# Two transformer layers with attention and routed mixture-of-experts feed-forward blocks

A Trainium2 kernel in raw Bass, and a series of changes to it. Each change is traced through the code, then its result is given.

The kernel runs a two-layer transformer on 16 tiles of 128 tokens, and each layer ends in experts to which tokens are routed. Routing scatters every token's row, with its gate and destination index in the last two columns, into expert-sorted slots in DRAM. `experts` then walks these tiles through a ring of four `xs` buffers: the sync engine loads a tile, the tensor engine transposes it and does the up and down matmuls, the scalar and vector engines apply activation, product and gate, and the gpsimd engine scatters the result to `ys`. The `steps` helper unrolls four tiles, loops over most of the rest in groups of four and unrolls the end, with the later stages trailing by one or two tiles. All ordering between engines comes from counted semaphores, where `wait` adds the starting credit of 18 and `wait_scatter` counts 16 per scatter.

## The inputs

The reference program's inputs, by name, type and shape:

~~~text
L0_attn_x: float32 [8, 256, 128]
L0_attn_Wq: float32 [128, 128]
L0_attn_bq: float32 [128]
L0_attn_Wk: float32 [128, 128]
L0_attn_bk: float32 [128]
L0_attn_Wv: float32 [128, 128]
L0_attn_bv: float32 [128]
L0_attn_Wo: float32 [128, 128]
L0_attn_bo: float32 [128]
L0_ffn_gate_w: float32 [8, 128]
L0_ffn_experts_gate_up: float32 [8, 352, 128]
L0_ffn_experts_down: float32 [8, 128, 176]
L0_ffn_shared_gate_w: float32 [352, 128]
L0_ffn_shared_up_w: float32 [352, 128]
L0_ffn_shared_down_w: float32 [128, 352]
L0_ffn_shared_expert_gate_w: float32 [1, 128]
L1_attn_Wq: float32 [128, 1024]
L1_attn_bq: float32 [1024]
L1_attn_Wkv: float32 [128, 256]
L1_attn_bkv: float32 [256]
L1_attn_Wo: float32 [1024, 128]
L1_ffn_wg_red: float32 [16, 128]
L1_ffn_wg: float32 [8, 16]
L1_ffn_w1: float32 [8, 128, 512]
L1_ffn_b1: float32 [8, 512]
L1_ffn_w2: float32 [8, 512, 128]
L1_ffn_b2: float32 [8, 128]
~~~

## The kernel

This version passes the check below. Parts that the changes do not touch are left out, as marked.

~~~python
from contextlib import ExitStack
import concourse.bass as bass
from concourse import mybir
ALU = mybir.AluOpType
ACT = mybir.ActivationFunctionType
AX = mybir.AxisListType
F32 = mybir.dt.float32
BF16 = mybir.dt.bfloat16
F16 = mybir.dt.float16
U32 = mybir.dt.uint32
I32 = mybir.dt.int32
P = 128
B, S = 8, 256
C = S // P
NT = B * C
NTOK = NT * P
EPS_LN = 1e-5
E = 8
CREDIT = 18
H0, D0 = 16, 8
I0 = 176
SI = 352
SJ = 3
K0 = 2
T0 = 40
QPARTS = (0, 0, 1, 0, 1, 2)
KPARTS = (0, 1, 0, 2, 1, 0)
NP0 = len(QPARTS)
MROW = NP0 * D0
VC = 3 * D0 + 1
# ... lines 31 to 35 left out
GD = 16
EPS_NORM = 1e-4
NEG = -3.0e38
DUMP = K0 * NTOK
ROW = P + 2
# ... lines 41 to 47 left out
def build(nc, a, out):
    ctx = ExitStack()
    with ctx:
        sems = []
        def sem(name, software_dma=False):
            s = ctx.enter_context(nc.semaphore(name))
            if not software_dma:
                sems.append(s)
            return s
        def sb(name, shape, dt=F32):
            return ctx.enter_context(nc.sbuf_tensor("sb_" + name, shape, dt))
        def wait(eng, s, count):
            if not isinstance(count, int) or count > 0:
                eng.wait_ge(s, count + CREDIT)
# ... lines 62 to 64 left out
        psum = ctx.enter_context(nc.psum_tensor("psum", [P, 8, 512], F32))
        bank = [psum[:, i, :] for i in range(8)]
        def wait_scatter(eng, s, count):
            if not isinstance(count, int) or count > 0:
                eng.wait_ge(s, count * 16)
        def at(i, n):
            return slice(i, i + n) if isinstance(i, int) else bass.ds(i, n)
# ... lines 72 to 113 left out
        HG = 4
# ... lines 115 to 138 left out
        qk_scr = nc.dram_tensor("qk_scr", [B, P, 3, 2, S], BF16, kind="Internal").ap()
        slots = [nc.dram_tensor(f"slots{n}", [t * P, ROW], F32, kind="Internal").ap() for n, t in ((0, T0), (1, T1))]
        ys = [nc.dram_tensor(f"ys{n}", [DUMP + T0 * P, P], F32, kind="Internal").ap() for n in range(2)]
        parts = {n: [] for n in ("sync", "scalar", "vector", "gpsimd", "tensor")}
        def on(engine):
            def add(f):
                parts[engine].append(f)
                return f
            return add
# ... lines 148 to 156 left out
            def link(self, eng, ins):
                self.inc(ins)
                self.sync(eng)
# ... lines 160 to 196 left out
        def _(sp):
# ... lines 198 to 212 left out
            sp.dma_start(w_gu0[:, :, :], a["gu0"]).then_inc(s_exp0, 16)
            sp.dma_start(w_dn0[:, :, 0, :], a["down0"][:, 0:P, :].rearrange("e i n -> i e n")).then_inc(s_exp0, 16)
            sp.dma_start(w_dn0[0:I0 - P, :, 1, :], a["down0"][:, P:I0, :].rearrange("e i n -> i e n")).then_inc(s_exp0, 16)
        N_W0, N_SHARED, N_EXP0 = 9, 4, 3
        @on("sync")
        def _(sp):
            for dst, name in ((w_q1[:, :], "Wq1"), (w_kv1[:, :], "Wkv1"), (w_red1[:, :], "red1"), (wg1[:, :], "wg1")):
                sp.dma_start(dst, a[name]).then_inc(s_w1, 16)
            with nc.allow_non_contiguous_dma(reason="a few bias columns"):
                sp.dma_start(b_q1[:, :], a["bq1"].rearrange("(h p) -> p h", p=P)).then_inc(s_w1, 16)
                sp.dma_start(b_kv1[:, :], a["bkv1"].rearrange("(h p) -> p h", p=P)).then_inc(s_w1, 16)
            sp.dma_start(w_o1[:, :, :], a["Wo1"].rearrange("(h p) n -> p h n", p=P)).then_inc(s_w1, 16)
# ... lines 225 to 227 left out
        def layer_stats(n):
            @on("vector")
            def _(v):
# ... lines 231 to 239 left out
                dve.sync(v)
                v.tensor_scalar(rvar[:, :], mv[:, :, 1], EPS_LN, None, ALU.add).then_inc(s_var, 1)
                wait(v, s_std, n + 1)
                dve.link(v, v.reciprocal(rstd[:, :], rtmp[:, :]))
# ... lines 244 to 249 left out
            def _(s):
                wait(s, s_var, n + 1)
                s.activation(rtmp[:, :], rvar[:, :], ACT.Sqrt).then_inc(s_std, 1)
# ... lines 253 to 278 left out
        def _(sp):
            wait(sp, s_pad_rows, 1)
            n = T0 // 4
            for dst, t in ((slots[0], T0), (slots[1], T1)):
                rows = dst.rearrange("(p t) r -> p t r", p=P)
                for j in range(0, t, n):
                    m = min(n, t - j)
                    sp.dma_start(rows[:, j:j + m, :], pad_rows[:, 0:m, :]).then_inc(s_slot_init, 16)
        N_ZERO = 4 + 3
        @on("sync")
        def _(sp):
            wait_dma(sp, s_slot_init, N_ZERO)
            wait_dma(sp, s_const, 1)
            for dst, t in ((slots[0], T0), (slots[1], T1)):
                rows = dst.rearrange("(p t) r -> p t r", p=P)
                with nc.allow_non_contiguous_dma(reason="one word of a padding row"):
                    sp.dma_start(rows[:, :, ROW - 1:ROW], cst("dump")[:, 0:t].unsqueeze(2)).then_inc(s_slot_init, 16)
        N_INIT = N_ZERO + 2
# ... lines 297 to 314 left out
        B_T, B_QK, B_V, B_D = bank[0], bank[1], bank[2], bank[3]
        B_G = (bank[4], bank[5])
# ... lines 317 to 326 left out
        def _(v):
# ... lines 328 to 365 left out
            def hidden(v, b, k, j):
# ... lines 367 to 369 left out
                wait(v, s_sg, n + 1)
                v.tensor_tensor(hid_s[k][:, j, :], silu_s[buf][:, :], B_G[buf][:, S:2 * S], ALU.mult).then_inc(s_hs, 1)
            pairs(v, dve, 10, step)
        @on("gpsimd")
        def _(g):
            def step(b, k, half):
                wait(g, s_xn, b + 1)
                tiles = at(b * C, C)
                g.tensor_copy(xr[:, tiles, 0:P], xn[k][:, :, :]).then_inc(s_xr, 1)
            pairs(g, None, 0, step)
        @on("scalar")
        def _(s):
            def evacuate_xT(b, k):
                wait(s, s_tx, b + 1)
                wait(s, s_dn, b - 1)
                s.copy(xT[k][:, :], B_T[:, 0:S]).then_inc(s_xT, 1)
            evacuate_xT(0, 0)
            def silu(b, k, j):
# ... lines 388 to 391 left out
            def step(b, k, half):
                wait(s, s_q32, b + 1)
                wait_dma(s, s_qst[k], half)
                s.copy(qp[k][:, 0, :], qk32[:, :]).then_inc(s_qh, 1)
                if not is_last(b):
                    evacuate_xT(b + 1, 1 - k)
                silu(b, k, 0)
                wait(s, s_r1, b + 1)
                s.copy(qp[k][:, 1, :], qkr[:, :]).then_inc(s_qm, 1)
                silu(b, k, 1)
                silu(b, k, 2)
# ... lines 403 to 444 left out
        def _(sp):
            def step(b, k, half):
                wait(sp, s_ql, b + 1)
                sp.dma_start(qk_scr[b].rearrange("p t z s -> p (t z s)"), qp[k][:, :, :].rearrange("p t s -> p (t s)")).then_inc(s_qst[k], 16)
            pairs(sp, None, 0, step)
# ... lines 450 to 472 left out
        def routing(n, picks, T):
            B_RANK, B_TOT, B_CNT = bank[6], bank[7], bank[7][:, 256:256 + E]
            def per_tile(ap):
                return ap.unsqueeze(2).broadcast_to([P, NT, E])
            def per_expert(ap):
                return ap.unsqueeze(1).broadcast_to([P, NT, E])
            @on("vector")
            def _(v):
# ... lines 481 to 483 left out
                dve.sync(v)
                wait(v, s_vp if n == 0 else s_lg, B)
                dve.link(v, v.tensor_reduce(gm[:, :], logits, AX.X, ALU.max))
                v.tensor_tensor(gates[:, :, :], logits, per_tile(gm[:, :]), ALU.subtract).then_inc(s_ex, 1)
                wait(v, s_ex, 2 + 2 * n)
                if n == 0:
                    dve.link(v, v.tensor_scalar(sig[:, :], sig[:, :], 1.0, None, ALU.add))
                    dve.link(v, v.reciprocal(sig[:, :], sig[:, :]))
                dve.link(v, v.tensor_reduce(gm[:, :], gates[:, :, :], AX.X, ALU.add))
                dve.link(v, v.reciprocal(gm[:, :], gm[:, :]))
                dve.link(v, v.tensor_tensor(gates[:, :, :], gates[:, :, :], per_tile(gm[:, :]), ALU.mult))
                src = gates
                for j in range(picks):
                    dve.link(v, v.tensor_reduce(wk[:, j, :], src[:, :, :], AX.X, ALU.max))
                    dve.link(v, v.tensor_tensor(cand[:, :, :], src[:, :, :], per_tile(wk[:, j, :]), ALU.is_equal))
                    dve.link(v, v.tensor_tensor(cand[:, :, :], cand[:, :, :], per_expert(cst("first")), ALU.mult))
                    dve.link(v, v.tensor_reduce(gm[:, :], cand[:, :, :], AX.X, ALU.max))
                    dve.link(v, v.tensor_tensor(pick[j][:, :, :], cand[:, :, :], per_tile(gm[:, :]), ALU.is_equal))
                    if j + 1 < picks:
                        dve.link(v, v.scalar_tensor_tensor(out=g2[:, :, :], in0=pick[j][:, :, :], scalar=-2.0,
                                                           in1=gates[:, :, :], op0=ALU.mult, op1=ALU.add))
                        src = g2
                if picks == 2:
                    ins = v.tensor_tensor(both16[:, :, :], pick[0][:, :, :], pick[1][:, :, :], ALU.add)
                else:
                    ins = v.tensor_copy(both16[:, :, :], pick[0][:, :, :])
                ins.then_inc(s_picked, 1)
# ... lines 511 to 514 left out
                dve.link(v, v.tensor_tensor(stepcmp[:, :, :], counts[:, :].unsqueeze(2).broadcast_to([P, E, NT]),
                                            cst("steps").unsqueeze(1).broadcast_to([P, E, NT]), ALU.is_gt))
                dve.link(v, v.tensor_reduce(ntile[:, :], stepcmp[:, :, :], AX.X, ALU.add))
                dve.link(v, v.tensor_scalar(start_[:, :], ntile[:, :], 0.0, 1.0, ALU.mult, ALU.add))
                dve.link(v, v.tensor_tensor_scan(cum[:, :], start_[:, :], ntile[:, :], 0.0, ALU.mult, ALU.add))
                dve.link(v, v.tensor_tensor(start_[:, :], cum[:, :], ntile[:, :], ALU.subtract))
                dve.link(v, v.tensor_scalar(start_[:, :], start_[:, :], float(P), None, ALU.mult))
                dve.link(v, v.tensor_tensor(g2[:, :, :], bank[6][:, 0:P].rearrange("p (i e) -> p i e", e=E),
                                            per_expert(start_[:, :]), ALU.add))
                for j in range(picks):
                    dve.link(v, v.tensor_tensor(cand[:, :, :], g2[:, :, :], pick[j][:, :, :], ALU.mult))
                    dve.link(v, v.tensor_reduce(posf[:, :], cand[:, :, :], AX.X, ALU.add))
                    dve.link(v, v.tensor_copy(pos[:, j, :], posf[:, :]))
                dve.link(v, v.tensor_tensor(tilecmp[:, 0:T, :],
                                            cst("tiles")[:, 0:T].unsqueeze(2).broadcast_to([P, T, E - 1]),
                                            cum[:, 0:E - 1].unsqueeze(1).broadcast_to([P, T, E - 1]), ALU.is_ge))
                dve.link(v, v.tensor_reduce(tef[:, 0:T], tilecmp[:, 0:T, :], AX.X, ALU.add))
                v.tensor_copy(te[:, 0:T], tef[:, 0:T]).then_inc(s_route, 1)
            @on("scalar")
            def _(s):
                wait(s, s_ex, 1 + 2 * n)
                if n == 0:
                    s.activation(sig[:, :], lg[:, :, E], ACT.Exp, scale=-1.0)
                s.activation(gates[:, :, :], gates[:, :, :], ACT.Exp).then_inc(s_ex, 1)
            @on("tensor")
            def _(t):
                wait(t, s_picked, 1 + 2 * n)
                flat = both16[:, :, :].rearrange("p i e -> p (i e)")
                t.matmul(B_TOT[:, 0:P], flat, ones16[:, :], start=True, stop=True).then_inc(s_ranked, 1)
                t.matmul(B_RANK[:, 0:P], before16[:, :], flat, start=True, stop=False)
                wait(t, s_picked, 2 + 2 * n)
                t.matmul(B_RANK[:, 0:P], tot16[:, :], tile_before16[:, :], start=False, stop=True)
                t.matmul(B_CNT, tot16[:, :], same16[:, :], start=True, stop=True).then_inc(s_ranked, 1)
            @on("gpsimd")
            def _(g):
                wait(g, s_route, n + 1)
                wait_dma(g, s_slot_init, N_INIT)
                for j in range(picks):
                    if j:
                        wait_scatter(g, s_scat[n], NT * j)
                    pool.inc(g.tensor_copy(xr[:, :, P], wk[:, j, :]))
                    pool.inc(g.tensor_copy(xr[:, :, P + 1].bitcast(U32), cst("token")[:, j * NT:(j + 1) * NT].bitcast(U32)))
                    pool.sync(g)
                    for i in range(NT):
                        g.indirect_dma_start(out=slots[n], out_offset=bass.IndirectOffsetOnAxis(ap=pos[:, j, i:i + 1], axis=0),
                                             in_=xr[:, i, :], in_offset=None).then_inc(s_scat[n], 16)
        s_scat = [sem(f"s_scat{n}", software_dma=True) for n in range(2)]
        s_lg = sem("s_lg")
# ... lines 563 to 579 left out
        NG = H0 // HG
        NU = H0 // 2 * C
# ... lines 582 to 596 left out
        B_PV, B_M = bank[6], bank[7]
        s_edge = sem("s_edge")
        @on("vector")
        def _(v):
            wait_dma(v, s_slot_init, N_INIT)
            v.memset(edge[:, :], -1.0).then_inc(s_edge, 1)
            for k in range(2):
                v.memset(stQ[k][:, :, :].rearrange("p h s -> p (h s)").bitcast(F32), 0.0).then_inc(s_edge, 1)
                v.memset(stK[k][:, :, :].rearrange("p h s -> p (h s)").bitcast(F32), 0.0).then_inc(s_edge, 1)
            wait(v, s_edge, 1)
            v.memset(edge[0:3, :], 0.0).then_inc(s_edge, 1)
        @on("sync")
        def _(sp):
            wait(sp, s_edge, 6)
            for k in range(2):
                sp.dma_start(stK[k][MROW:MROW + 3, :, :].rearrange("p h s -> p (h s)"), edge[3:6, :]).then_inc(s_init_st, 16)
            def load(b, k, half):
                wait_dma(sp, s_qst[k], half + 1)
                wait(sp, s_s2, (b - 1) * NG * C)
                z = stQ[k][MROW:MROW + 3, :, :].rearrange("p h s -> p (h s)")
                sp.dma_start(z, edge[0:3, :]).then_inc(s_stk[k], 16)
                src = qk_scr[b].rearrange("(h d) t z s -> t z d h s", d=D0)
                for g in range(NP0):
                    sp.dma_start(stQ[k][g * D0:(g + 1) * D0, :, :], src[QPARTS[g], 0]).then_inc(s_stk[k], 16)
                    sp.dma_start(stK[k][g * D0:(g + 1) * D0, :, :], src[KPARTS[g], 1]).then_inc(s_stk[k], 16)
            def maxima(b, k):
                wait(sp, s_mp, b + 1)
                for t in range(3):
                    for c in range(C):
                        sp.dma_start(stQ[k][MROW + t:MROW + t + 1, :, c * P:(c + 1) * P],
                                     mp[c * H0:(c + 1) * H0, t, :]).then_inc(s_m[k], 16)
            load(0, 0, 0)
            load(1, 1, 0)
            maxima(0, 0)
            def step(b, k, half):
                if is_last(b):
                    return
                maxima(b + 1, 1 - k)
                if not (isinstance(b, int) and b + 2 >= B):
                    load(b + 2, k, half + 1)
            pairs(sp, None, 0, step)
        N_STK, N_M = 1 + 2 * NP0, 3 * C
        UNITS = ((0, 4), (4, 10), (10, 16), (16, 16))
        @on("tensor")
        def _(t):
# ... lines 642 to 681 left out
            def project(b):
                wait(t, s_on, (b + 1) * NG)
                wait(t, s_mp, b + 2 if not is_last(b) else B)
                for sc in range(C):
                    mm = t.transpose(B_M[:, sc * P:(sc + 1) * P], onorm[:, sc, :], ident)
# ... lines 687 to 694 left out
            def step(b, k, half):
                nhalf = half + k
                for g in range(NG):
                    scores(b, k, half, g)
                    if g == 3 and not is_last(b):
                        turn_maxima(b + 1, 1 - k)
                    if not is_last(b):
                        for u in range(*UNITS[g]):
                            scores_max(b + 1, 1 - k, nhalf, u)
                    if g:
                        values(b, g - 1)
                values(b, NG - 1)
                project(b)
            pairs(t, None, 0, step)
        @on("scalar")
        def _(s):
            def step(b, k, half):
                for g in range(NG):
                    for c in range(C):
                        n = (b * NG + g) * C + c
                        wait(s, s_s2, n + 1)
                        wait(s, s_pl, n - 1)
                        s.activation(p32[c][:, :, :].rearrange("p h s -> p (h s)"),
                                     B_S2[c].rearrange("p n s -> p (n s)"), ACT.Exp, scale=SCALE0)
                        wait(s, s_pv, b * NG + g - 1)
                        s.activation(ph[g % 2][c][:, :, :].rearrange("p h s -> p (h s)"),
                                     B_S2[c].rearrange("p n s -> p (n s)"), ACT.Exp, scale=SCALE0).then_inc(s_p, 1)
            pairs(s, None, 0, step)
        @on("vector")
        def _(v):
# ... lines 725 to 743 left out
            def divide(b, g):
                wait(v, s_pv, b * NG + g + 1)
                pv = B_PV[:, 0:C * HG * VC].rearrange("p (n q) -> p n q", q=VC)
                dve.inc(v.tensor_reduce(o8[:, :, :], pv[:, :, 0:3 * D0].rearrange("p n (t d) -> p n d t", t=3), AX.X, ALU.add))
                dve.link(v, v.reciprocal(den[:, :], pv[:, :, 3 * D0]))
                if g == 0:
                    wait(v, s_ot, b)
                for sc in range(C):
                    ins = v.tensor_tensor(
                        onorm[:, sc, g * HG * D0:(g + 1) * HG * D0].rearrange("p (n d) -> p n d", d=D0),
                        o8[:, sc * HG:(sc + 1) * HG, :],
                        den[:, sc * HG:(sc + 1) * HG].unsqueeze(2).broadcast_to([P, HG, D0]), ALU.mult)
                ins.then_inc(s_on, 1)
                wait(v, s_on, b * NG + g + 1)
            for u in range(NU):
                maximum(0, 0, u)
            maxima_parts(0)
            def step(b, k, half):
                for g in range(NG):
                    u0, u1 = UNITS[g]
                    mid = (u0 + u1) // 2
                    if not is_last(b):
                        for u in range(u0, mid):
                            maximum(b + 1, 1 - k, u)
                    low_part(b, g, 0)
                    if g == 3 and not is_last(b):
                        wait_dma(v, s_m[k], (half + 1) * N_M)
                        maxima_parts(b + 1)
                    if not is_last(b):
                        for u in range(mid, u1):
                            maximum(b + 1, 1 - k, u)
                    low_part(b, g, 1)
                    if g:
                        divide(b, g - 1)
                divide(b, NG - 1)
                wait(v, s_ot, b + 1)
                v.tensor_copy(oT[:, :, :].rearrange("p c n -> p (c n)"), B_M[:, 0:C * P]).then_inc(s_oT, 1)
                wait(v, s_wo, b + 1)
                tiles = at(b * C, C)
                v.tensor_tensor(x_sb[:, tiles, :], B_M[:, 0:C * P].rearrange("p (c n) -> p c n", c=C), x_sb[:, tiles, :],
                                ALU.add).then_inc(s_x1, 1)
            pairs(v, dve, 2 * (3 + 2 * NG), step)
        @on("sync")
        def _(sp):
            wait(sp, s_pv, B * NG)
            wait(sp, s_pl, B * NG * C)
            sp.dma_start(w_up1[:, :, :], a["w1"].rearrange("e p n -> p e n")).then_inc(s_exp1, 16)
            for c in range(4):
                sp.dma_start(w_dn1[:, c, :, :], a["w2"].rearrange("e (c p) n -> c p e n", p=P)[c]).then_inc(s_exp1, 16)
            sp.dma_start(b_up1[:, :, :].rearrange("p e n -> p (e n)"), row_bcast(a["b1"])).then_inc(s_exp1, 16)
            sp.dma_start(b_dn1[:, :, :].rearrange("p e n -> p (e n)"), row_bcast(a["b2"])).then_inc(s_exp1, 16)
        xs = [sb(f"xs{r}", [P, ROW]) for r in range(4)]
        xsT = [sb(f"xsT{k}", [P, P]) for k in range(2)]
        act_t = [sb(f"act_t{k}", [P, HID1]) for k in range(2)]
        hid = [sb(f"hid{k}", [P, HID1]) for k in range(2)]
        hidT = [sb(f"hidT{k}", [P, HID1]) for k in range(2)]
        y = [sb(f"y{r}", [P, P]) for r in range(4)]
        y0 = [sb(f"yb{r}", [P, P]) for r in range(2)]
        names = ("tx", "xT", "up", "ac", "hd", "ht", "hT", "dn", "y")
        def experts(n, T):
            q = {m: sem(f"e{n}_{m}") for m in names}
            q_part = sem(f"e{n}_part")
            q_ld = [sem(f"e{n}_ld{r}") for r in range(4)]
            q_sc = [sem(f"e{n}_sc{r}", software_dma=True) for r in range(4)]
            KC = 2 if n == 0 else 4
            B_X, B_G2, B_H, B_Y = bank[0:2], bank[2:4], bank[4:6], bank[6:8]
            def steps(eng, chain, k, step):
                for t in range(0, 4):
                    step(t, t, 0)
                def body(i):
                    for r in range(4):
                        step(i * 4 + 4 + r, r, i + 1)
                if chain is None:
                    with eng.Fori(0, T // 4 - 2) as i:
                        body(i)
                else:
                    chain.loop(eng, T // 4 - 2, k, body)
                for t in range(T - 4, T + 2):
                    step(t, t % 4, t // 4)
            def ring(r, turn, d):
                return (r + d) % 4, turn + (r + d) // 4
            def has(t):
                return not isinstance(t, int) or 0 <= t < T
            @on("sync")
            def _(sp):
                wait_scatter(sp, s_scat[n], NT * (K0 if n == 0 else 1))
                def load(t, r, turn):
                    if has(t):
                        wait_scatter(sp, q_sc[r], turn)
                        sp.dma_start(xs[r][:, :], slots[n][at(t * P, P), :]).then_inc(q_ld[r], 16)
                load(0, 0, 0)
                steps(sp, None, 0, lambda t, r, turn: load(t + 1, *ring(r, turn, 1)))
            def expert(eng, t):
                return nc.values_load(te[0:1, at(t, 1)],
                                      engines=[eng.engine], min_val=0, max_val=E - 1)
            @on("tensor")
            def _(pe):
                wait_dma(pe, s_exp0 if n == 0 else s_exp1, N_EXP0 if n == 0 else N_EXP1)
                wait(pe, s_x1 if n == 0 else s_x2, B)
                def turn_x(t, r, turn):
                    if has(t):
                        wait_dma(pe, q_ld[r], turn + 1)
                        wait(pe, q["xT"], t - 1)
                        pe.transpose(B_X[r % 2][:, 0:P], xs[r][:, 0:P], ident).then_inc(q["tx"], 1)
                def step(t, r, turn):
                    turn_x(t + 1, *ring(r, turn, 1))
                    e = expert(pe, t) if has(t) else None
                    e_down = expert(pe, t - 2) if has(t - 2) else None
                    if has(t):
                        k = r % 2
                        wait(pe, q["xT"], t + 1)
                        wait(pe, q["hd"] if n == 0 else q["ac"], t - 1)
                        if n == 0:
                            pe.matmul(B_G2[k][:, 0:2 * I0], xsT[k][:, :], w_gu0[:, e, :], start=True, stop=True).then_inc(q["up"], 1)
                        else:
                            pe.matmul(B_G2[k][:, :], xsT[k][:, :], w_up1[:, e, :], start=True, stop=True).then_inc(q["up"], 1)
                    if has(t - 1):
                        k = (r - 1) % 2
                        wait(pe, q["hd"], t)
                        wait(pe, q["hT"], t - 2)
                        for j in range(KC):
                            mm = pe.transpose(B_H[k][:, j * P:(j + 1) * P], hid[k][:, j * P:(j + 1) * P], ident)
                        mm.then_inc(q["ht"], 1)
                    if has(t - 2):
                        k = r % 2
                        wait(pe, q["hT"], t - 1)
                        wait(pe, q["y"], t - 3)
                        for j in range(KC):
                            w = w_dn0[:, e_down, j, :] if n == 0 else w_dn1[:, j, e_down, :]
                            mm = pe.matmul(B_Y[k][:, 0:P], hidT[k][:, j * P:(j + 1) * P], w, start=(j == 0), stop=(j == KC - 1))
                        mm.then_inc(q["dn"], 1)
                turn_x(0, 0, 0)
                steps(pe, None, 0, step)
            @on("scalar")
            def _(s):
                def take_x(t, r):
                    if has(t):
                        wait(s, q["tx"], t + 1)
                        wait(s, q["up"], t - 1)
                        s.copy(xsT[r % 2][:, :], B_X[r % 2][:, 0:P]).then_inc(q["xT"], 1)
                def step(t, r, turn):
                    take_x(t + 1, (r + 1) % 4)
                    if has(t):
                        k = r % 2
                        if n == 0:
                            wait(s, q["up"], t + 1)
                            wait(s, q["hd"], t - 1)
                            s.activation(act_t[k][:, 0:I0], B_G2[k][:, 0:I0], ACT.Silu).then_inc(q["ac"], 1)
                        else:
                            wait(s, q["ac"], t + 1)
                            wait(s, q["ht"], t - 1)
                            s.activation(hid[k][:, :], act_t[k][:, :], ACT.Gelu).then_inc(q["hd"], 1)
                    if has(t - 1):
                        k = (r - 1) % 2
                        wait(s, q["ht"], t)
                        wait(s, q["dn"], t - 2)
                        s.copy(hidT[k][:, 0:KC * P], B_H[k][:, 0:KC * P]).then_inc(q["hT"], 1)
                take_x(0, 0)
                steps(s, None, 0, step)
            @on("vector")
            def _(v):
                wait(v, s_route, n + 1)
                if n == 0:
                    for k in range(2):
                        dve.link(v, v.memset(hid[k][:, I0:2 * P], 0.0))
                def step(t, r, turn):
                    e = expert(v, t) if n and has(t) else None
                    e_down = expert(v, t - 2) if n and has(t - 2) else None
                    if has(t):
                        k = r % 2
                        wait(v, q["up"], t + 1)
                        if n == 0:
                            wait(v, q["ac"], t + 1)
                            wait(v, q["ht"], t - 1)
                            v.tensor_tensor(hid[k][:, 0:I0], act_t[k][:, 0:I0], B_G2[k][:, I0:2 * I0], ALU.mult).then_inc(q["hd"], 1)
                        else:
                            wait(v, q["hd"], t - 1)
                            v.tensor_tensor(act_t[k][:, :], B_G2[k][:, :], b_up1[:, e, :], ALU.add).then_inc(q["ac"], 1)
                    if has(t - 2):
                        rr, _ = ring(r, turn, -2)
                        wait(v, q["dn"], t - 1)
                        src = B_Y[r % 2][:, 0:P]
                        if n:
                            dve.link(v, v.tensor_tensor(y0[r % 2][:, :], src, b_dn1[:, e_down, :], ALU.add))
                            src = y0[r % 2][:, :]
                        v.tensor_scalar(y[rr][:, :], src, xs[rr][:, P:P + 1], None, ALU.mult).then_inc(q["y"], 1)
                steps(v, dve, 4 if n else 0, step)
            @on("gpsimd")
            def _(g):
                def step(t, r, turn):
                    if has(t - 2):
                        rr, _ = ring(r, turn, -2)
                        wait(g, q["y"], t - 1)
                        g.sem_inc(q_part, 1)
                        g.indirect_dma_start(out=ys[n], out_offset=bass.IndirectOffsetOnAxis(
                            ap=xs[rr][:, P + 1:P + 2].bitcast(U32), axis=0), in_=y[rr][:, :], in_offset=None).then_inc(q_sc[rr], 16)
                steps(g, None, 0, step)
            return q_sc
        s_x2 = sem("s_x2")
        @on("vector")
        def _(v):
            wide = [P, NT, P]
            dve.sync(v)
            wait(v, s_x1, B)
            dve.link(v, v.tensor_tensor(side[:, :, :], side[:, :, :], sig[:, :].unsqueeze(2).broadcast_to(wide), ALU.mult))
            dve.link(v, v.tensor_tensor(side[:, :, :], side[:, :, :], bo_row[:, :].unsqueeze(1).broadcast_to(wide), ALU.add))
            dve.link(v, v.tensor_tensor(x_sb[:, :, :], x_sb[:, :, :], side[:, :, :], ALU.add))
        s_sc0 = experts(0, T0)
        s_side = sem("s_side")
        @on("sync")
        def _(sp):
            for q in s_sc0:
                wait_scatter(sp, q, T0 // 4)
            for j, dst in ((0, side[:, :, :]), (1, xnT1[:, :].rearrange("p (i d) -> p i d", d=P))):
                sp.dma_start(dst, ys[0][j * NTOK:(j + 1) * NTOK, :].rearrange("(i p) d -> p i d", p=P)).then_inc(s_side, 16)
        @on("vector")
        def _(v):
            wait_dma(v, s_side, 2)
            dve.link(v, v.tensor_tensor(x_sb[:, :, :], x_sb[:, :, :], side[:, :, :], ALU.add))
            dve.link(v, v.tensor_tensor(x_sb[:, :, :], x_sb[:, :, :], xnT1[:, :].rearrange("p (i d) -> p i d", d=P), ALU.add))
        s_xn1 = sem("s_xn1")
        s_xr1 = sem("s_xr1")
        s_tx1 = sem("s_tx1")
        s_xT1 = sem("s_xT1")
        s_xnT = sem("s_xnT")
        s_red = sem("s_red")
        s_redT = sem("s_redT")
        s_lgm = sem("s_lgm")
        s_wg = sem("s_wg")
        s_wgt = sem("s_wgt")
        redT = [bench.take("attention", [S], partitions=GD) for k in range(2)]
        B_RED, B_LG = bank[1], bank[2]
        @on("vector")
        def _(v):
            wait_dma(v, s_w1, N_W1)
            dve.link(v, v.tensor_tensor(wg1s[:, :], wg1[:, :], wg1[:, :], ALU.mult))
            dve.link(v, v.tensor_reduce(wgn[:, 0:1], wg1s[:, :], AX.X, ALU.add))
            v.tensor_scalar(wgn[:, 0:1], wgn[:, 0:1], EPS_NORM * EPS_NORM, None, ALU.max).then_inc(s_wg, 1)
            wait(v, s_wg, 2)
            dve.link(v, v.reciprocal(wgn[:, 1:2], wgn[:, 1:2]))
            for a_, b_ in ((0, 1), (2, 1)):
                dve.link(v, v.tensor_tensor(wgn[:, 2:3], wgn[:, a_:a_ + 1], wgn[:, b_:b_ + 1], ALU.mult))
            dve.link(v, v.tensor_scalar(wgn[:, 2:3], wgn[:, 2:3], -0.5, 1.5, ALU.mult, ALU.add))
            dve.link(v, v.tensor_tensor(wgn[:, 1:2], wgn[:, 1:2], wgn[:, 2:3], ALU.mult))
            v.tensor_scalar(wg1s[:, :], wg1[:, :], wgn[:, 1:2], None, ALU.mult).then_inc(s_wg, 1)
            wait(v, s_wgt, 1)
            v.tensor_copy(wgT[:, :], B_LG[0:GD, 0:E]).then_inc(s_wg, 1)
        @on("scalar")
        def _(s):
            wait(s, s_wg, 1)
            s.activation(wgn[:, 1:2], wgn[:, 0:1], ACT.Sqrt).then_inc(s_wg, 1)
        @on("tensor")
        def _(t):
            wait(t, s_wg, 3)
            for q in s_sc0:
                wait_scatter(t, q, T0 // 4)
            t.transpose(B_LG[0:GD, 0:E], wg1s[:, :], ident[0:E, 0:E]).then_inc(s_wgt, 1)
        layer_stats(1)
        @on("vector")
        def _(v):
            normalise(v, 0, 0, s_xn1)
            def step(b, k, half):
                if not is_last(b):
                    wait(v, s_tx1, b)
                    wait(v, s_xr1, b)
                    normalise(v, b + 1, 1 - k, s_xn1)
                wait(v, s_lgm, b + 1)
                v.tensor_copy(lg[:, at(b * C, C), 0:E], B_LG[:, 0:C * E].rearrange("p (c e) -> p c e", c=C)).then_inc(s_lg, 1)
            pairs(v, None, 0, step)
        @on("gpsimd")
        def _(g):
            wait_scatter(g, s_scat[0], NT * K0)
            def step(b, k, half):
                wait(g, s_xn1, b + 1)
                g.tensor_copy(xr[:, at(b * C, C), 0:P], xn[k][:, :, :]).then_inc(s_xr1, 1)
                wait(g, s_xT1, b + 1)
                g.tensor_copy(xnT1[:, at(b * S, S)], xT[k][:, :]).then_inc(s_xnT, 1)
            pairs(g, None, 0, step)
        @on("scalar")
        def _(s):
            def take_xT(b, k):
                wait(s, s_tx1, b + 1)
                wait(s, s_red, b - 1)
                wait(s, s_xnT, b - 1)
                s.copy(xT[k][:, :], B_T[:, 0:S]).then_inc(s_xT1, 1)
            take_xT(0, 0)
            def step(b, k, half):
                wait(s, s_red, b + 1)
                wait(s, s_lgm, b - 1)
                s.copy(redT[k][:, :], B_RED[0:GD, 0:S]).then_inc(s_redT, 1)
                if not is_last(b):
                    take_xT(b + 1, 1 - k)
            pairs(s, None, 0, step)
        @on("tensor")
        def _(t):
            def turn(b, k):
                wait(t, s_xn1, b + 1)
                wait(t, s_xT1, b)
                for c in range(C):
                    mm = t.transpose(B_T[:, c * P:(c + 1) * P], xn[k][:, c, :], ident)
                mm.then_inc(s_tx1, 1)
            turn(0, 0)
            wait(t, s_wg, 4)
            def step(b, k, half):
                wait(t, s_xT1, b + 1)
                wait(t, s_redT, b)
                t.matmul(B_RED[0:GD, 0:S], w_red1[:, :], xT[k][:, :], start=True, stop=True).then_inc(s_red, 1)
                if not is_last(b):
                    turn(b + 1, 1 - k)
                wait(t, s_redT, b + 1)
                wait(t, s_lg, b)
                for c in range(C):
                    mm = t.matmul(B_LG[:, c * E:(c + 1) * E], redT[k][:, c * P:(c + 1) * P], wgT[:, :], start=True, stop=True)
                mm.then_inc(s_lgm, 1)
            pairs(t, None, 0, step)
# ... lines 1059 to 1073 left out
        LEFT = P + S
# ... lines 1075 to 1083 left out
        oT1 = [bench.take("attention", [H1, S]) for k in range(2)]
        pe_T = cst("pe")
        B_Q, B_S, B_TT, B_O, B_W = bank[0:2], bank[2:4], bank[4:6], bank[6], bank[7]
        TURNS = (slice(0, P), slice(P, 2 * P), slice(2 * P, 3 * P))
        def heads(eng, chain, k_links, stages, extra=()):
            def run(b, k, h, upto):
                for lag, f in stages:
                    hh = h - lag
                    bb, kk = (b, k) if 0 <= hh < H1 else (b - 1, 1 - k)
                    if hh >= H1 or (isinstance(bb, int) and bb < 0):
                        continue
                    hh %= H1
                    f(bb, kk, hh, bb * H1 + hh)
            def step(b, k, half):
                for h in range(H1):
                    run(b, k, h, H1)
                    for where, f in extra:
                        if where == h:
                            f(b, k)
# ... lines 1103 to 1109 left out
        def _(g):
            for b in range(2):
                g.tensor_copy(xb[b][:, :], xnT1[:, b * S:(b + 1) * S]).then_inc(s_xb, 1)
            def step(b, k, half):
                if not (isinstance(b, int) and b + 2 >= B):
                    wait(g, s_kv, b + 1)
                    g.tensor_copy(xb[k][:, :], xnT1[:, at((b + 2) * S, S)]).then_inc(s_xb, 1)
            pairs(g, None, 0, step)
        @on("tensor")
        def _(t):
# ... lines 1120 to 1134 left out
            def scores(b, k, h, H):
# ... lines 1136 to 1142 left out
                t.matmul(o[:, 2 * P:LEFT], ident16[:, :], mask16[:, :], start=False, stop=True).then_inc(s_S, 1)
            def turn(b, k, h, H):
                wait(t, s_Pn, H + 1)
                wait(t, s_PT, H - 1)
# ... lines 1147 to 1155 left out
            def project(b, k):
                wait(t, s_o, (b + 1) * H1)
                wait(t, s_kT, b + 2 if not is_last(b) else B)
                for c in range(C):
                    for h in range(H1):
# ... lines 1161 to 1166 left out
            keys_values(0, 0)
            heads(t, None, 0, ((4, values), (3, turn), (1, scores), (0, queries)), ((5, last_project), (6, next_keys_values)))
            project(B - 1, 1)
        @on("vector")
        def _(v):
            def queries(b, k, h, H):
                wait(v, s_Q, H + 1)
                wait(v, s_S, H - 1)
                v.scalar_tensor_tensor(out=qT[h % 2][:, :], in0=B_Q[h % 2][:, 0:S], scalar=b_q1[:, h:h + 1], in1=pe_T,
                                       op0=ALU.add, op1=ALU.add).then_inc(s_q, 1)
            def maxima(b, k, h, H):
                wait(v, s_S, H + 1)
# ... lines 1179 to 1181 left out
                wait(v, s_P, H - 3)
                v.tensor_scalar(negmax[h % 4][:, :], rowmax[h % 2][:, :], -SCALE1, None, ALU.mult).then_inc(s_nm, 1)
            def divide(b, k, h, H):
                wait(v, s_P, H + 1)
                r = h % 4
                dve.link(v, v.reciprocal(rowsum[r][:, :], rowsum[r][:, :]))
                v.tensor_scalar(prob[r][:, 0:P], prob[r][:, 0:P], rowsum[r][:, 0:1], None, ALU.mult)
                v.tensor_scalar(prob[r][:, P:LEFT], prob[r][:, P:LEFT], rowsum[r][:, 1:2], None, ALU.mult).then_inc(s_Pn, 1)
            def take_T(b, k, h, H):
                wait(v, s_T, H + 1)
                wait(v, s_V, H - 1)
                v.tensor_copy(probT[h % 2][:, :], B_TT[h % 2][:, 0:LEFT]).then_inc(s_PT, 1)
            def keys_values(b, k):
                wait(v, s_kv, b + 1)
                v.scalar_tensor_tensor(out=kT[k][:, :], in0=B_W[:, 0:S], scalar=b_kv1[:, 0:1], in1=pe_T,
                                       op0=ALU.add, op1=ALU.add)
                v.tensor_copy(v1[k][:, :], B_W[:, S:2 * S]).then_inc(s_kT, 1)
            def next_keys_values(b, k):
                if not is_last(b):
                    keys_values(b + 1, 1 - k)
            def add_to_stream(b, k):
                wait(v, s_W, b + 1)
                rows = x_sb[:, at(b * C, C), :]
                v.tensor_tensor(rows, B_W[:, 0:S].rearrange("p (c n) -> p c n", c=C), rows, ALU.add).then_inc(s_x2, 1)
            def last_stream(b, k):
                if not isinstance(b, int) or b > 0:
# ... lines 1208 to 1232 left out
        def _(sp):
            for q in s_sc1:
                wait_scatter(sp, q, T1 // 4)
            for n in range(4):
                sp.dma_start(side[:, n * N4:(n + 1) * N4, :],
                             ys[1][n * N4 * P:(n + 1) * N4 * P, :].rearrange("(i p) d -> p i d", p=P)).then_inc(s_piece[n], 16)
            for n in range(4):
                wait(sp, s_sum, n + 1)
                sp.dma_start(out.rearrange("(i p) d -> p i d", p=P)[:, n * N4:(n + 1) * N4, :],
                             x_sb[:, n * N4:(n + 1) * N4, :]).then_inc(s_out[n], 16)
            for n in range(4):
                wait_dma(sp, s_out[n], 1)
        @on("vector")
        def _(v):
            for n in range(4):
                wait_dma(v, s_piece[n], 1)
                rows = slice(n * N4, (n + 1) * N4)
                v.tensor_tensor(x_sb[:, rows, :], x_sb[:, rows, :], side[:, rows, :], ALU.add).then_inc(s_sum, 1)
        block = ctx.enter_context(nc.Block())
        @block.gpsimd
        def _(g):
            for s in sems:
                g.sem_inc(s, CREDIT)
            for f in parts["gpsimd"]:
                f(g)
        @block.sync
        def _(e):
            for f in parts["sync"]:
                f(e)
        @block.scalar
        def _(e):
            for f in parts["scalar"]:
                f(e)
        @block.vector
        def _(e):
            for f in parts["vector"]:
                f(e)
        @block.tensor
        def _(e):
            for f in parts["tensor"]:
                f(e)
# ... lines 1274 to 1298 left out
def kernel(**inputs):
# ... lines 1300 to 1321 left out
    aps = {k: nc.dram_tensor(k, v.shape, mybir.dt.from_np(v.dtype), kind="ExternalInput").ap() for k, v in arrays.items()}
    out = nc.dram_tensor("out", (NTOK, P), F32, kind="ExternalOutput").ap()
# ... lines 1324 to 1327 left out
~~~

## The check

Each version is built for the chip and then run in the instruction-level simulator with its race detector on. The run must end, and the outputs must be finite and agree with the reference within bounds. A version can fail by a data race (a PSUM bank conflict among them), a semaphore race, a deadlock, NaN or inf, wrong values, a read of memory that it has not written, or a refusal by the build. The simulator fills memory that was never written with NaN and refuses most reads of bytes that still belong to an earlier tile.

## Change 1, to the kernel above

~~~diff
--- before.py
+++ after.py
@@ -793,13 +793,14 @@
             sp.dma_start(b_up1[:, :, :].rearrange("p e n -> p (e n)"), row_bcast(a["b1"])).then_inc(s_exp1, 16)
             sp.dma_start(b_dn1[:, :, :].rearrange("p e n -> p (e n)"), row_bcast(a["b2"])).then_inc(s_exp1, 16)
         xs = [sb(f"xs{r}", [P, ROW]) for r in range(4)]
+        ends = [sb(f"ends{r}", [P, 2]) for r in range(4)]
         xsT = [sb(f"xsT{k}", [P, P]) for k in range(2)]
         act_t = [sb(f"act_t{k}", [P, HID1]) for k in range(2)]
         hid = [sb(f"hid{k}", [P, HID1]) for k in range(2)]
         hidT = [sb(f"hidT{k}", [P, HID1]) for k in range(2)]
         y = [sb(f"y{r}", [P, P]) for r in range(4)]
         y0 = [sb(f"yb{r}", [P, P]) for r in range(2)]
-        names = ("tx", "xT", "up", "ac", "hd", "ht", "hT", "dn", "y")
+        names = ("tx", "en", "xT", "up", "ac", "hd", "ht", "hT", "dn", "y")
         def experts(n, T):
             q = {m: sem(f"e{n}_{m}") for m in names}
             q_part = sem(f"e{n}_part")
@@ -827,12 +828,14 @@
             @on("sync")
             def _(sp):
                 wait_scatter(sp, s_scat[n], NT * (K0 if n == 0 else 1))
-                def load(t, r, turn):
+                def load(t, r):
                     if has(t):
-                        wait_scatter(sp, q_sc[r], turn)
+                        wait(sp, q["tx"], t - 3)
+                        wait(sp, q["en"], t - 3)
                         sp.dma_start(xs[r][:, :], slots[n][at(t * P, P), :]).then_inc(q_ld[r], 16)
-                load(0, 0, 0)
-                steps(sp, None, 0, lambda t, r, turn: load(t + 1, *ring(r, turn, 1)))
+                for t in range(4):
+                    load(t, t)
+                steps(sp, None, 0, lambda t, r, turn: load(t + 4, r))
             def expert(eng, t):
                 return nc.values_load(te[0:1, at(t, 1)],
                                       engines=[eng.engine], min_val=0, max_val=E - 1)
@@ -910,6 +913,9 @@
                     e = expert(v, t) if n and has(t) else None
                     e_down = expert(v, t - 2) if n and has(t - 2) else None
                     if has(t):
+                        wait_dma(v, q_ld[r], turn + 1)
+                        wait_scatter(v, q_sc[r], turn)
+                        v.tensor_copy(ends[r][:, :].bitcast(U32), xs[r][:, P:P + 2].bitcast(U32)).then_inc(q["en"], 1)
                         k = r % 2
                         wait(v, q["up"], t + 1)
                         if n == 0:
@@ -922,21 +928,23 @@
                     if has(t - 2):
                         rr, _ = ring(r, turn, -2)
                         wait(v, q["dn"], t - 1)
+                        wait(v, q["en"], t - 1)
                         src = B_Y[r % 2][:, 0:P]
                         if n:
                             dve.link(v, v.tensor_tensor(y0[r % 2][:, :], src, b_dn1[:, e_down, :], ALU.add))
                             src = y0[r % 2][:, :]
-                        v.tensor_scalar(y[rr][:, :], src, xs[rr][:, P:P + 1], None, ALU.mult).then_inc(q["y"], 1)
+                        v.tensor_scalar(y[rr][:, :], src, ends[rr][:, 0:1], None, ALU.mult).then_inc(q["y"], 1)
                 steps(v, dve, 4 if n else 0, step)
             @on("gpsimd")
             def _(g):
                 def step(t, r, turn):
                     if has(t - 2):
                         rr, _ = ring(r, turn, -2)
+                        wait(g, q["en"], t - 1)
                         wait(g, q["y"], t - 1)
                         g.sem_inc(q_part, 1)
                         g.indirect_dma_start(out=ys[n], out_offset=bass.IndirectOffsetOnAxis(
-                            ap=xs[rr][:, P + 1:P + 2].bitcast(U32), axis=0), in_=y[rr][:, :], in_offset=None).then_inc(q_sc[rr], 16)
+                            ap=ends[rr][:, 1:2].bitcast(U32), axis=0), in_=y[rr][:, :], in_offset=None).then_inc(q_sc[rr], 16)
                 steps(g, None, 0, step)
             return q_sc
         s_x2 = sem("s_x2")
~~~

The change copies the last two columns of each `xs[r]` into a new `ends[r]`, reads scale and offset from there, and issues loads four tiles ahead behind `q["tx"]` and `q["en"]`. Two things are to be checked: whether every read of `xs[r]` has finished when `load` refills it, and whether every read of `ends[r]` and `y[r]` has finished when the vector engine rewrites them.

Slot `r` holds tiles four apart, so loading tile `t` replaces tile `t - 4`. Two instructions read that tile from `xs[r]`: its `pe.transpose`, which is increment `t - 3` of `q["tx"]`, and its `tensor_copy` into `ends[r]`, increment `t - 3` of `q["en"]`. `load` waits for `t - 3` on both, and the Trainium skill's page "PSUM — Partial Sum Buffer" states that increments attached to engine instructions fire on completion. The `tensor_scalar` and the scatter now read `ends`, so no reader of `xs[r]` is left when the load starts.

Before the copy for tile `t`, the vector engine runs `wait_scatter(v, q_sc[r], turn)`. That is 16 increments for each of the `turn` earlier scatters from slot `r`, the last being that of tile `t - 4`. This scatter had waited for `q["y"]` at `t - 3`, so the `tensor_scalar` that read `ends[r]` has finished as well. `y[r]` is rewritten two steps later in the same stream, behind the same wait. The awaited scatter needs no vector, scalar or tensor step later than `t - 2`, so the wait can be met.

Verdict: it passes the check.

Result: the version passed the check.

## Change 2, to the kernel above

~~~diff
--- before.py
+++ after.py
@@ -847,12 +847,11 @@
                         pe.transpose(B_X[r % 2][:, 0:P], xs[r][:, 0:P], ident).then_inc(q["tx"], 1)
                 def step(t, r, turn):
                     turn_x(t + 1, *ring(r, turn, 1))
-                    e = expert(pe, t) if has(t) else None
-                    e_down = expert(pe, t - 2) if has(t - 2) else None
                     if has(t):
                         k = r % 2
                         wait(pe, q["xT"], t + 1)
                         wait(pe, q["hd"] if n == 0 else q["ac"], t - 1)
+                        e = expert(pe, t)
                         if n == 0:
                             pe.matmul(B_G2[k][:, 0:2 * I0], xsT[k][:, :], w_gu0[:, e, :], start=True, stop=True).then_inc(q["up"], 1)
                         else:
@@ -868,8 +867,9 @@
                         k = r % 2
                         wait(pe, q["hT"], t - 1)
                         wait(pe, q["y"], t - 3)
+                        e = expert(pe, t - 2)
                         for j in range(KC):
-                            w = w_dn0[:, e_down, j, :] if n == 0 else w_dn1[:, j, e_down, :]
+                            w = w_dn0[:, e, j, :] if n == 0 else w_dn1[:, j, e, :]
                             mm = pe.matmul(B_Y[k][:, 0:P], hidT[k][:, j * P:(j + 1) * P], w, start=(j == 0), stop=(j == KC - 1))
                         mm.then_inc(q["dn"], 1)
                 turn_x(0, 0, 0)
~~~

The change moves the tensor engine's two `expert` loads from the start of `step` to just before the matmuls that use them, after their waits. Two things are to be checked: whether each matmul's weights are indexed by the expert of its own tile, `t` or `t - 2`, and whether the registers those loads take in the new order fit what the engine has across all of `steps`.

`expert(pe, t)` reads `te[0:1, at(t, 1)]`. The first load now stands in the `has(t)` block, and only the up matmul on `xsT[k]` uses it, behind `wait(pe, q["xT"], t + 1)`. The second stands in the `has(t - 2)` block, where it rebinds `e` before `w` is built for `hidT[k]`, the operand of tile `t - 2`. The `has(t - 1)` block between them uses no expert. Each matmul therefore gets its own tile's index. `te` is ready, because `turn_x(0, 0, 0)` waits for a load that follows scatters issued after `s_route`.

The loads keep their conditions. The first four steps emit 4 and 2, the loop body 4 and 4, and the last six steps 4 and 6, which makes 24 per layer in both orders. Earlier, `e` and `e_down` were both held from the start of a step, `e_down` across two blocks. Now the last use of the first value precedes the load of the second. The new order needs no more registers at any point than the kernel it starts from, which builds.

Verdict: it passes the check.

Result: the version passed the check.

## Change 3, to the kernel above

~~~diff
--- before.py
+++ after.py
@@ -907,8 +907,6 @@
                     for k in range(2):
                         dve.link(v, v.memset(hid[k][:, I0:2 * P], 0.0))
                 def step(t, r, turn):
-                    e = expert(v, t) if n and has(t) else None
-                    e_down = expert(v, t - 2) if n and has(t - 2) else None
                     if has(t):
                         k = r % 2
                         wait(v, q["up"], t + 1)
@@ -918,13 +916,15 @@
                             v.tensor_tensor(hid[k][:, 0:I0], act_t[k][:, 0:I0], B_G2[k][:, I0:2 * I0], ALU.mult).then_inc(q["hd"], 1)
                         else:
                             wait(v, q["hd"], t - 1)
+                            e = expert(v, t)
                             v.tensor_tensor(act_t[k][:, :], B_G2[k][:, :], b_up1[:, e, :], ALU.add).then_inc(q["ac"], 1)
                     if has(t - 2):
                         rr, _ = ring(r, turn, -2)
                         wait(v, q["dn"], t - 1)
                         src = B_Y[r % 2][:, 0:P]
                         if n:
-                            dve.link(v, v.tensor_tensor(y0[r % 2][:, :], src, b_dn1[:, e_down, :], ALU.add))
+                            e = expert(v, t - 2)
+                            dve.link(v, v.tensor_tensor(y0[r % 2][:, :], src, b_dn1[:, e, :], ALU.add))
                             src = y0[r % 2][:, :]
                         v.tensor_scalar(y[rr][:, :], src, xs[rr][:, P:P + 1], None, ALU.mult).then_inc(q["y"], 1)
                 steps(v, dve, 4 if n else 0, step)
~~~

The change moves the vector engine's `expert` loads in the second layer from the start of `step` to just before the two additions that use them. Two things are to be checked: whether the registers that the loads and `dve` take in the new order fit what the engine has, and whether `b_up1` and `b_dn1` are indexed by the experts of tiles `t` and `t - 2` respectively.

With `n` equal to 1, the old `step` loaded `e` under `has(t)` and `e_down` under `has(t - 2)`. The new loads stand in the same two blocks, in the `else` of `if n == 0` and under `if n:`, so the conditions match. That gives 4 and 2 in the first four steps, 4 and 4 in the loop body, and 4 and 6 in the last six steps, 24 in all. The first layer still emits none. Two values were held at once before; now the first is used before the second is loaded. `dve` keeps one `dve.link` in each step of the loop body, which is the 4 passed to `steps` for a body of four steps. Register demand does not rise above that of the kernel it starts from.

`b_up1[:, e, :]` uses `expert(v, t)`, loaded on the line above it, and is added to tile `t`'s `B_G2[k]` after `q["up"]` reaches `t + 1`. `b_dn1[:, e, :]` uses the rebound `expert(v, t - 2)`, added to `B_Y[r % 2]` after `q["dn"]` reaches `t - 1`, which is tile `t - 2`. Both reads of `te` stay behind `wait(v, s_route, n + 1)`. Each bias row matches its tile.

Verdict: it passes the check.

Result: the version passed the check.

## Change 4, on top of change 1

~~~diff
--- before.py
+++ after.py
@@ -940,7 +940,6 @@
                 def step(t, r, turn):
                     if has(t - 2):
                         rr, _ = ring(r, turn, -2)
-                        wait(g, q["en"], t - 1)
                         wait(g, q["y"], t - 1)
                         g.sem_inc(q_part, 1)
                         g.indirect_dma_start(out=ys[n], out_offset=bass.IndirectOffsetOnAxis(
~~~

The change removes the gpsimd engine's wait on `q["en"]` before each scatter, leaving its wait on `q["y"]`. Two things are to be checked: whether `q["y"]` reaching its count implies that the copy into `ends[rr]` for that tile has finished, and whether the scatter's read of `ends[rr]` stays ordered before the vector engine's next write to it.

In step `t` the gpsimd engine scatters tile `t - 2` after `wait(g, q["y"], t - 1)`. Increment `t - 1` of `q["y"]` belongs to the `tensor_scalar` of tile `t - 2`. The vector engine issues that instruction behind its own `wait(v, q["en"], t - 1)`, and increment `t - 1` of `q["en"]` is the copy of tile `t - 2` into `ends[rr]`. So `q["y"]` cannot reach `t - 1` until that copy has completed. For tile 0 the chain is copy, `q["en"]` at 1, `tensor_scalar`, `q["y"]` at 1, scatter. The removed wait was already implied.

The next write to the same `ends[rr]` is the copy for tile `t + 2`, in vector step `t + 2`. Before it stands `wait_scatter(v, q_sc[r], turn)`. For tile 4 in slot 0, `turn` is 1 and the wait asks for 16, which is the whole of tile 0's scatter. A later scatter from the slot cannot fill that count early, because it needs this very copy first. The offsets have been read when the copy starts, so the read and the rewrite are ordered.

Verdict: it passes the check.

Result: the version passed the check.

## Change 5, on top of change 4

~~~diff
--- before.py
+++ after.py
@@ -943,7 +943,7 @@
                         wait(g, q["y"], t - 1)
                         g.sem_inc(q_part, 1)
                         g.indirect_dma_start(out=ys[n], out_offset=bass.IndirectOffsetOnAxis(
-                            ap=ends[rr][:, 1:2].bitcast(U32), axis=0), in_=y[rr][:, :], in_offset=None).then_inc(q_sc[rr], 16)
+                            ap=xs[rr][:, P + 1:P + 2].bitcast(U32), axis=0), in_=y[rr][:, :], in_offset=None).then_inc(q_sc[rr], 16)
                 steps(g, None, 0, step)
             return q_sc
         s_x2 = sem("s_x2")
~~~

The change makes the scatter take its row offsets from column `P + 1` of `xs[rr]` instead of from `ends[rr]`. Two things are to be checked: whether the wait on `q["y"]` orders this read after the tile's load into `xs[rr]`, and whether `load`, with its waits on `q["tx"]` and `q["en"]`, cannot refill `xs[rr]` until the scatter has read its offsets.

The scatter of tile `t - 2` follows `wait(g, q["y"], t - 1)`, so the `tensor_scalar` of that tile has finished. Before it the vector engine had waited for `q["en"]`, whose copy was issued behind `wait_dma(v, q_ld[r], turn + 1)`. The tile's own load into `xs[rr]` is therefore complete before the offsets are read. For tile 0 this chain covers the first load into `xs[0]` and no further one.

The sync engine calls `load(4, 0)` in its step 0, after the loads of tiles 0 to 3. It waits only for `q["tx"]` and `q["en"]` at 1, which the transpose and the `tensor_copy` of tile 0 supply. The scatter of tile 0 needs `q["y"]` at 1, which comes after the up matmul, the activation, the second transpose, the down matmul and the gate. The wait on `q_sc[r]` sits in the vector engine before the copy into `ends[r]`; for tile 0 its `turn` is 0 and it is skipped, so it does not hold `load(4, 0)`. Tile 4's rows of 130 words can thus replace column 129 of `xs[0]` while the scatter has yet to read it. Read and write are unordered, a data race, and tile 0's results can go to tile 4's rows.

Verdict: it fails with a data race.

Result: the version failed with a data race.

~~~text
RaceCondition: Single-core race (core 0)
READ(sb_xs0) without proper synchronization with prior op WRITE(sb_xs0) that updates e0_ld0 to 50, but this READ only waited on e0_ld0 >= 34. The prior op is SDMA packets on HWDGE queue of SP (qSPDynamicHW) engines 0,1,2,3,4,5,6,7,8,9,10,11,12,13,14,15 (#210 on engine 0).
Prior Instruction I-899 :  SP DMACopy wait:S[e0_en]>=19 out=[dt.float32@sb_xs0_set:[[130, 128], [1, 130]]] in=[dt.float32@slots0_set+66560:[[130, 128], [1, 130]]] queue=qSPDynamicHW mode=Copy oob_is_err=True cce_op=AluOpType.bypass single_packet=False ant_dge_precooked=True  update:S[e0_ld0]+=16
[cut]
~~~
